# A change to a kernel

A Trainium2 kernel in raw Bass. Each change is traced through the code before it is run; then its result is given, and at the end why.

## The inputs

From the reference program:

~~~python
kernel_name = 'mk_sandwich_d1_jaxref_r8_d73b58'
~~~

The reference program's inputs, by name, type and shape:

~~~text
L0_attn_x: float32 [8, 1024, 128]
L0_attn_ln_w: float32 [2, 128]
L0_attn_ln_b: float32 [2, 128]
L0_attn_W_in: float32 [2, 128, 512]
L0_attn_b_in: float32 [2, 512]
L0_attn_conv_w: float32 [2, 256, 4]
L0_attn_conv_b: float32 [2, 256]
L0_attn_W_xproj: float32 [2, 256, 96]
L0_attn_W_dt: float32 [2, 64, 256]
L0_attn_b_dt: float32 [2, 256]
L0_attn_A_log: float32 [2, 256, 16]
L0_attn_D: float32 [2, 256]
L0_attn_W_out: float32 [2, 256, 128]
L0_attn_b_out: float32 [2, 128]
L0_attn_Wg: float32 [256, 128]
L0_attn_bg: float32 [128]
L0_attn_Wv: float32 [256, 128]
L0_attn_bv: float32 [128]
L0_ffn_router_w: float32 [128, 8]
L0_ffn_w1: float32 [8, 128, 512]
L0_ffn_b1: float32 [8, 512]
L0_ffn_w2: float32 [8, 512, 128]
L0_ffn_b2: float32 [8, 128]
L0_ffn_gamma: float32 [8, 128]
L0_ffn_beta: float32 [8, 128]
~~~

## The kernel

This version passes the check below. Parts that the changes do not touch are left out, as marked.

~~~python
from contextlib import ExitStack
import concourse.bass as bass
from concourse import mybir
F32 = mybir.dt.float32
F32R = mybir.dt.float32r
U32 = mybir.dt.uint32
ALU = mybir.AluOpType
ACT = mybir.ActivationFunctionType
P = 128
ROWS, STEPS, DM = 8, 1024, 128
DI, NS, RANK, TAPS = 256, 16, 64, 4
NH = DI // P
CH = 512
NCH = STEPS // CH
UNITS = 2 * NCH
CPG = P // NS
GPH = P // CPG
GROUPS = NH * GPH
SLOTS = UNITS * GROUPS
TILES = STEPS // P
PAD = TAPS - 1
HRING, XRING, DRING = 8, 8, 3
LAG = 4
EPS_IN, EPS_OUT = 1e-5, 1e-6
NE, FF = 8, 512
FT = FF // P
TC = 512
NTC = ROWS * STEPS // TC
TT = TC // P
class Signal:
    def __init__(self, ctx, nc, name, per):
        self.sem, self.per = ctx.enter_context(nc.semaphore(name)), per
    def at(self, row, count):
        value = row * self.per + count
        return max(value, 0) if isinstance(value, int) else value
def unit_of(u):
    return (0, u) if u < NCH else (1, 2 * NCH - 1 - u)
def group_of(g):
    half, j = divmod(g, GPH)
    tile, r = j % 4, j // 4
    jj = 4 * tile + r
    return half, jj, jj % 8, 2 * half + jj // 8, tile, r
def decay_buffer(s):
    if s >= DRING:
        return s % DRING, s - DRING
    return s, max(e for e in range(-DRING - 1, 0) if (SLOTS + e) % DRING == s)
AHEAD = [0] * 12 + [1, 2, 3, 4, 5, 5, 4, 3, 2, 1] + [0] * 10
def inputs_made(s):
    return range(s + 1 + AHEAD[(s - 1) % GROUPS], s + 2 + AHEAD[s % GROUPS])
def directed(ap, direction):
    return ap if direction == 0 else ap[:, ::-1]
def build(nc, x, ln_w, ln_b, W_in, b_in, conv_w, conv_b, W_xproj, W_dt, b_dt, A_log, Dp, W_out,
          b_out, Wg, bg, Wv, bv, router_w, w1, b1, w2, b2, gamma, beta, out):
    ctx = ExitStack()
    with ctx:
        x3_dram = nc.dram_tensor("x3_scratch", (ROWS * STEPS, DM), F32, kind="Internal").ap()
        ident = ctx.enter_context(nc.sbuf_tensor("ident", [P, P], F32))
        cols = ctx.enter_context(nc.sbuf_tensor("cols", [P, 124], F32))
        mhalf = ctx.enter_context(nc.sbuf_tensor("mhalf", [P, 8], F32))
# ... lines 60 to 64 left out
STACK_DMAS = 4 * 16
LOADS = 21 * 16
PREP_DVE = 39
C_LNW, C_LNB, C_BIN, C_CONVB, C_BDT, C_D, C_BOUT, C_BG, C_BV, C_B1, C_A = \
    0, 2, 4, 12, 16, 20, 24, 26, 27, 28, 60
def mamba(nc, ctx, ident, cols, mhalf, x, ln_w, ln_b, W_in, b_in, conv_w, conv_b, W_xproj, W_dt,
          b_dt, A_log, Dp, W_out, b_out, Wg, bg, Wv, bv, b1, x3_dram):
    def sb(name, shape, dt=F32):
        return ctx.enter_context(nc.sbuf_tensor(name, shape, dt))
    def pb(name, shape):
        return ctx.enter_context(nc.psum_tensor(name, shape, F32))
    def sig(name, per):
        return Signal(ctx, nc, name, per)
# ... lines 78 to 133 left out
    D = pb("D", [P, DRING, CH])
    U = pb("U", [P, 2, CH])
    Y = pb("Y", [P, CH])
    W = pb("W", [P, NH, CH])
# ... lines 138 to 144 left out
    sp_ticks, pool_ticks, dve_ticks = (sig(n, 0) for n in ("sp_ticks", "pool_ticks", "dve_ticks"))
# ... lines 146 to 213 left out
    def dram_row(view, b):
        return view[b] if isinstance(b, int) else view[bass.ds(b, 1), :, :, :].rearrange("o p t d -> (o p) t d")
# ... lines 216 to 218 left out
        def load(dst, src):
            sp.dma_start(dst, src).then_inc(loaded.sem, 16)
            load.n += 16
        load.n = 0
        for at, t in ((C_LNW, ln_w), (C_LNB, ln_b), (C_BIN, b_in), (C_CONVB, conv_b), (C_BDT, b_dt),
                      (C_D, Dp), (C_BOUT, b_out), (C_B1, b1)):
# ... lines 225 to 263 left out
        def load_residual(b):
            sp.dma_start(x3[:, :, :], dram_row(x_rows, b)).then_inc(xres_loaded.sem, 16)
# ... lines 266 to 336 left out
        def softplus_residue(b, u, half):
            pool.wait_ge(exp_ready.sem, exp_ready.at(b, u + 1))
            pool.wait_ge(back_ready.sem, back_ready.at(b, u + 1))
            nc.gpsimd.tensor_tensor(w1p[:, half, :], ex[:, half, :], w1p[:, half, :], ALU.subtract) \
                .then_inc(resid_ready.sem, 1)
# ... lines 342 to 347 left out
        def low_u(b, u, half):
            pool.wait_ge(uhi_ready.sem, uhi_ready.at(b, NH * u + half + 1))
            pool.wait_ge(ustack_loaded[half].sem, ustack_loaded[half].at(b, STACK_DMAS * u))
            nc.gpsimd.tensor_tensor(ulo[:, half, :], u2[:, half, :], uhi[:, half, :].bitcast(F32), ALU.subtract) \
                .then_inc(ulo_ready.sem, 1)
# ... lines 353 to 444 left out
        def evacuate_x2(b):
            act.wait_ge(x2_turned.sem, x2_turned.at(b, 1))
            act.wait_ge(z_mm.sem, z_mm.at(b, 0))
            nc.scalar.activation(x2T[:, PAD:PAD + STEPS], W[:, :, :].rearrange("p a t -> p (a t)"),
                                 ACT.Copy).then_inc(x2T_ready.sem, 1)
        def conv(b, u, half):
            d, _ = unit_of(u)
            act.wait_ge(xp_mm.sem, xp_mm.at(b, NH * u + half + 1))
            nc.scalar.activation(W[:, half, :], W[:, half, :], ACT.Identity,
                                 bias=cbias[:, 2 * d + half:2 * d + half + 1]).then_inc(conv_ready.sem, 1)
# ... lines 455 to 466 left out
        def tanh_z(b, u):
            act.wait_ge(z_ready.sem, z_ready.at(b, NH * (u + 1)))
            act.wait_ge(xp_ready.sem, xp_ready.at(b, NH * (u + 1)))
            nc.scalar.activation(th[:, :, :], W[:, :, :], ACT.Tanh, scale=0.5).then_inc(thz_ready.sem, 1)
        def take_dt(b, u):
            act.wait_ge(dt_mm.sem, dt_mm.at(b, u + 1))
            act.wait_ge(dp_mm.sem, dp_mm.at(b, NH * u))
            nc.scalar.activation(dtT[:, :], W[0:RANK, 0, :], ACT.Copy).then_inc(dt_ready.sem, 1)
        def take_b(b, u):
            act.wait_ge(b_mm.sem, b_mm.at(b, u + 1))
            act.wait_ge(dbx_ready.sem, dbx_ready.at(b, GROUPS * (u - 1)))
            nc.scalar.activation(Brep[:, u % 2, :], W[:, 0, :], ACT.Copy).then_inc(b_ready.sem, 1)
        def take_c(b, u):
            act.wait_ge(c_mm.sem, c_mm.at(b, u + 1))
            act.wait_ge(hc_ready.sem, hc_ready.at(b, GROUPS // 2 * (u - 1)))
            nc.scalar.activation(Crep[:, u % 2, :], W[:, 0, :], ACT.Copy).then_inc(c_ready.sem, 1)
# ... lines 483 to 490 left out
        def softplus_exp(b, u):
            act.wait_ge(abs_ready.sem, abs_ready.at(b, NH * (u + 1)))
            nc.scalar.activation(ex[:, :, :], ex[:, :, :], ACT.Exp, scale=-1.0).then_inc(exp_ready.sem, 1)
        def softplus_one(b, u):
            act.wait_ge(exp_ready.sem, exp_ready.at(b, u + 1))
            act.wait_ge(delta_ready.sem, delta_ready.at(b, NH * u))
            nc.scalar.activation(w1p[:, :, :], ex[:, :, :], ACT.Identity, bias=ones[:, 0:1]).then_inc(onep_ready.sem, 1)
        def softplus_back(b, u):
            act.wait_ge(onep_ready.sem, onep_ready.at(b, u + 1))
            nc.scalar.activation(w1p[:, :, :], w1p[:, :, :], ACT.Identity, bias=ones[:, 1:2]).then_inc(back_ready.sem, 1)
        def softplus_ln(b, u):
            act.wait_ge(u_ready.sem, u_ready.at(b, NH * u))
            act.wait_ge(dlo_ready.sem, dlo_ready.at(b, NH * u))
            nc.scalar.activation(lg[:, :, :], ex[:, :, :], ACT.Ln, bias=ones[:, 0:1]).then_inc(ln_ready.sem, 1)
        def split_delta(b, u, half):
            act.wait_ge(delta_ready.sem, delta_ready.at(b, NH * u + half + 1))
            act.wait_ge(dstack_loaded[half].sem, dstack_loaded[half].at(b, STACK_DMAS * u))
            nc.scalar.activation(dhi[:, half, :], lg[:, half, :], ACT.Copy).then_inc(dhi_ready.sem, 1)
        def split_u(b, u, half):
            act.wait_ge(u_ready.sem, u_ready.at(b, NH * u + half + 1))
            act.wait_ge(ustack_loaded[half].sem, ustack_loaded[half].at(b, STACK_DMAS * u))
            nc.scalar.activation(uhi[:, half, :], u2[:, half, :], ACT.Copy).then_inc(uhi_ready.sem, 1)
# ... lines 513 to 630 left out
    def _(dve):
        prep = made["prep_dve"].sem
        count = [0]
        def step(instruction):
            instruction.then_inc(prep, 1)
            count[0] += 1
            dve.wait_ge(prep, count[0])
# ... lines 638 to 690 left out
        def fix_edge(b, u, half):
            d, _ = unit_of(u)
            dve.wait_ge(conv_ready.sem, conv_ready.at(b, NH * u + half + 1))
            at = W[:, half, 0:3] if d == 0 else W[:, half, CH - 3:CH]
            nc.vector.tensor_tensor(at, at, edge[:, d, :, half], ALU.add).then_inc(edge_done.sem, 1)
# ... lines 696 to 707 left out
        def softplus_sum(b, u):
            dve.wait_ge(ln_ready.sem, ln_ready.at(b, u + 1))
            dve.wait_ge(relu_ready.sem, relu_ready.at(b, NH * (u + 1)))
            nc.vector.tensor_tensor(lg[:, :, :], lg[:, :, :], rl[:, :, :], ALU.add).then_inc(sp_sum.sem, 1)
# ... lines 712 to 754 left out
        def gated_sum(b, c):
            V = W[:, 1, :]
# ... lines 757 to 860 left out
        def turn(src, signal):
            for t in range(TILES):
                last = nc.tensor.transpose(W[:, t // 4, P * (t % 4):P * (t % 4) + P], src[:, t, :], ident[:, :])
            last.then_inc(signal.sem, 1)
        def turn_x2(b):
            pe.wait_ge(sz_ready.sem, sz_ready.at(b, 0))
            pe.wait_ge(x2_ready.sem, x2_ready.at(b, TILES))
            turn(tok, x2_turned)
# ... lines 869 to 919 left out
        def product_delta(b, u, half):
            d, _ = unit_of(u)
            pe.wait_ge(dt_ready.sem, dt_ready.at(b, u + 1))
            nc.tensor.matmul(W[:, half, :], Wdt[:, d, P * half:P * half + P], dtT[:, :],
                             start=True, stop=True).then_inc(dp_mm.sem, 1)
# ... lines 925 to 975 left out
        def turn_sum(b):
            pe.wait_ge(a4_ready.sem, a4_ready.at(b, NCH))
            turn(a4[:, :].rearrange("p (t d) -> p t d", d=DM), a4_turned)
# ... lines 979 to 1066 left out
def experts(nc, ctx, ident, cols, mhalf, router_w, w1, w2, b2, gamma, beta, x3_dram, out):
    def sb(name, shape, dt=F32):
        return ctx.enter_context(nc.sbuf_tensor(name, shape, dt))
    def sig(name, per):
        return Signal(ctx, nc, name, per)
    W1 = sb("W1", [P, NE, FF])
    W2 = sb("W2", [P, NE, FT, DM])
    w2mean = sb("w2mean", [P, NE, FT])
    gam = sb("gam", [P, NE, DM])
    router = sb("router", [P, NE])
    betad = sb("betad", [TT * NE, TT, DM])
    b2row = sb("b2row", [1, NE, DM])
    b2mean = sb("b2mean", [1, NE])
    ones1 = sb("ones1", [1, P])
    iota_i = sb("iota_i", [P, TT, NE], mybir.dt.int32)
    iota = sb("iota", [P, TT, NE])
    x3 = sb("x3c", [P, 2, TT, DM])
    xln = sb("xln", [P, 2, TT, DM])
    xlnT = sb("xlnT", [P, 2, TC])
    st = sb("st", [P, TT, 6])
    mv = sb("mv", [P, TT, 2])
    rs = sb("rs", [P, 2, TT])
# ... lines 1089 to 1095 left out
    gates = sb("gates", [P, 2, TT, NE])
    gT = sb("gT", [TT * NE, P])
    acc = sb("acc", [P, 2, TT, DM])
    hT = sb("hT", [P, 4, TC])
    sq = sb("sq", [P, 2, TT, DM])
    ssq = sb("ssq", [P, 2, TT])
    es = sb("es", [P, 2, 3, TT])
    wexp = sb("wexp", [P, 2, TT, DM])
# ... lines 1104 to 1106 left out
    Hb = ctx.enter_context(nc.psum_tensor("Hb", [P, 4, TC], F32))
    Ob = ctx.enter_context(nc.psum_tensor("Ob", [P, 2, TT, DM], F32))
    Ta = ctx.enter_context(nc.psum_tensor("Ta", [P, TC], F32))
    Tb = ctx.enter_context(nc.psum_tensor("Tb", [P, TC], F32))
    SMALL = (2 + TT) * 16
    JT = NE * FT
    sp_ticks, pool_ticks, dve_ticks = (sig(n, 0) for n in ("sp_ticks2", "pool_ticks2", "dve_ticks2"))
    small_loaded = sig("small_loaded", 0)
    w1_loaded = [sig(f"w1_{e}_loaded", 0) for e in range(NE)]
# ... lines 1116 to 1118 left out
    w2_centred = sig("w2_centred", 0)
    b2_step = sig("b2_step", 0)
    beta_zero = sig("beta_zero", 0)
    const2 = sig("const2", 0)
# ... lines 1123 to 1125 left out
    xln_ready = sig("xln_ready", TT)
    xln_turned = sig("xln_turned", 1)
    xlnT_ready = sig("xlnT_ready", 1)
    logits_mm = sig("logits_mm", 1)
    logits_ready = sig("logits_ready", 1)
    top_ready = sig("top_ready", TT)
    topi_ready = sig("topi_ready", TT)
# ... lines 1133 to 1141 left out
    acc_ready = sig("acc_ready", 1)
    h_mm = sig("h_mm", JT)
    gelu_ready = sig("gelu_ready", JT)
    o_mm = sig("o_mm", JT)
    res_ready = sig("res_ready", NE)
    ssq_ready = sig("ssq_ready", NE * TT)
    evar_ready = sig("evar_ready", NE)
    erstd_ready = sig("erstd_ready", NE)
    escale_ready = sig("escale_ready", NE)
    wexp_ready = sig("wexp_ready", NE * TT)
    acc_added = sig("acc_added", NE)
# ... lines 1153 to 1159 left out
    def at(view, c):
        return view[c] if isinstance(c, int) else view[bass.ds(c, 1), :, :, :].rearrange("o p t d -> (o p) t d")
    def chunks(eng, prepare, body):
        prepare(0, 0)
        body(0, 0, True, False)
        body(1, 1, True, True)
        with eng.Fori(1, NTC // 2 - 1) as pair:
            body(pair * 2, 0, True, True)
            body(pair * 2 + 1, 1, True, True)
        body(NTC - 2, 0, True, True)
        body(NTC - 1, 1, False, True)
    block = ctx.enter_context(nc.Block())
    @block.sync
    def _(sp):
        sp.dma_start(x3[:, 0], x3_v[0]).then_inc(x3c_loaded[0].sem, 16)
        sp.dma_start(router[:, :], router_w).then_inc(small_loaded.sem, 16)
        sp.dma_start(b2row[:, :, :], b2.rearrange("(o e) d -> o e d", o=1)).then_inc(b2_loaded.sem, 16)
        sp.dma_start(W1[:, 0, :], w1[0]).then_inc(w1_loaded[0].sem, 16)
        sp.dma_start(W2[:, 0], w2[0].rearrange("(f p) d -> p f d", p=P)).then_inc(w2_loaded[0].sem, 16)
        sp.dma_start(gam[:, :, :].rearrange("p e d -> p (e d)"),
                     gamma.rearrange("(o e) d -> o (e d)", o=1).to_broadcast([P, NE * DM])) \
            .then_inc(small_loaded.sem, 16)
        sp.wait_ge(beta_zero.sem, 1)
        for t in range(TT):
            sp.dma_start(betad[NE * t:NE * t + NE, t, :], beta).then_inc(small_loaded.sem, 16)
        for e in range(1, NE):
            sp.dma_start(W1[:, e, :], w1[e]).then_inc(w1_loaded[e].sem, 16)
            sp.dma_start(W2[:, e], w2[e].rearrange("(f p) d -> p f d", p=P)).then_inc(w2_loaded[e].sem, 16)
        def load_x3(c, p):
            sp.wait_ge(final_ready.sem, final_ready.at(c, -1))
            sp.sem_inc(sp_ticks.sem, 1)
            sp.dma_start(x3[:, p], at(x3_v, c)).then_inc(x3c_loaded[p].sem, 16)
        def store(c, p):
            sp.wait_ge(final_ready.sem, final_ready.at(c, 1))
            sp.sem_inc(sp_ticks.sem, 1)
            sp.dma_start(at(out_v, c), acc[:, p]).then_inc(stored[p].sem, 16)
        def body(c, p, has_next, has_last):
            if has_next:
                load_x3(c + 1, 1 - p)
            if has_last:
                store(c - 1, 1 - p)
        chunks(nc.sync, lambda c, p: None, body)
        store(NTC - 1, 1)
        for p in range(2):
            sp.wait_ge(stored[p].sem, stored[p].at(NTC, 0))
    @block.gpsimd
    def _(pool):
        nc.gpsimd.memset(betad[:, :, :], 0.0).then_inc(beta_zero.sem, 1)
        nc.gpsimd.memset(ones1[:, :], 1.0).then_inc(const2.sem, 1)
        nc.gpsimd.iota(iota_i[:, :, :], pattern=[[0, TT], [1, NE]], base=0, channel_multiplier=0) \
            .then_inc(const2.sem, 1)
        def rstd(var, ve, r, scale, eps, done, c):
            nc.gpsimd.tensor_scalar(ve, var, scale, eps, ALU.mult, ALU.add).then_inc(done.sem, 1)
            pool.wait_ge(done.sem, done.at(c, 1))
            nc.gpsimd.tensor_tensor(r, ve, mhalf[:, 0:TT], ALU.pow).then_inc(done.sem, 1)
        def prepare(c, p):
            pool.wait_ge(stats_done.sem, stats_done.at(c, 2 * TT))
            pool.sem_inc(pool_ticks.sem, 1)
            rstd(mv[:, :, 1], rs[:, 0, :], rs[:, 1, :], 1.0, EPS_IN, rstd_done, c)
        def body(c, p, has_next, has_last):
            for e in range(NE):
                q = e % 2
                pool.wait_ge(ssq_ready.sem, ssq_ready.at(c, TT * (e + 1)))
                pool.sem_inc(pool_ticks.sem, 1)
                nc.gpsimd.tensor_scalar(es[:, q, 0, :], ssq[:, q, :], 1.0 / DM, EPS_OUT, ALU.mult, ALU.add) \
                    .then_inc(evar_ready.sem, 1)
                pool.wait_ge(evar_ready.sem, evar_ready.at(c, e + 1))
                pool.wait_ge(escale_ready.sem, escale_ready.at(c, e - 1))
                nc.gpsimd.tensor_tensor(es[:, q, 1, :], es[:, q, 0, :], mhalf[:, 0:TT], ALU.pow) \
                    .then_inc(erstd_ready.sem, 1)
                pool.wait_ge(wexp_ready.sem, wexp_ready.at(c, TT * (e + 1)))
                if e == 0:
                    pool.wait_ge(acc_ready.sem, acc_ready.at(c, 1))
                pool.wait_ge(acc_added.sem, acc_added.at(c, e))
                nc.gpsimd.tensor_tensor(acc[:, p], acc[:, p], wexp[:, q], ALU.add).then_inc(acc_added.sem, 1)
                if e == 0 and has_last:
                    pool.wait_ge(stats2_done.sem, stats2_done.at(c - 1, 2 * TT))
                    pool.sem_inc(pool_ticks.sem, 1)
                    rstd(mv2[:, :, 1], rs2[:, 0, :], rs2[:, 1, :], 1.0, EPS_IN, rstd2_done, c - 1)
                if e == 2 and has_next:
                    prepare(c + 1, 1 - p)
        chunks(nc.gpsimd, prepare, body)
        pool.wait_ge(stats2_done.sem, stats2_done.at(NTC - 1, 2 * TT))
        rstd(mv2[:, :, 1], rs2[:, 0, :], rs2[:, 1, :], 1.0, EPS_IN, rstd2_done, NTC - 1)
    @block.scalar
    def _(act):
        def take_xlnT(c, p):
            act.wait_ge(xln_turned.sem, xln_turned.at(c, 1))
            act.wait_ge(h_mm.sem, h_mm.at(c, -JT))
            nc.scalar.activation(xlnT[:, p, :], Ta[:, :], ACT.Copy).then_inc(xlnT_ready.sem, 1)
        def gate_tanh(c, p):
            act.wait_ge(gap_ready.sem, gap_ready.at(c, 1))
            nc.scalar.activation(gap[:, :], gap[:, :], ACT.Tanh, scale=0.5).then_inc(gtanh_ready.sem, 1)
        def take_gT(c, p):
            act.wait_ge(gates_turned.sem, gates_turned.at(c, 1))
            act.wait_ge(beta_mm.sem, beta_mm.at(c, 0))
            nc.scalar.activation(gT[:, :], Tb[0:TT * NE, 128:256], ACT.Copy).then_inc(gT_ready.sem, 1)
        def take_beta(c, p):
            act.wait_ge(beta_mm.sem, beta_mm.at(c, 1))
            act.wait_ge(stored[p].sem, stored[p].at(c, -8 * p))
            nc.scalar.activation(acc[:, p].rearrange("p t d -> p (t d)"), Ta[:, :], ACT.Copy) \
                .then_inc(acc_ready.sem, 1)
        def prepare(c, p):
            take_xlnT(c, p)
            gate_tanh(c, p)
            take_gT(c, p)
            take_beta(c, p)
        def gelu(c, t):
            act.wait_ge(h_mm.sem, h_mm.at(c, t + 1))
            act.wait_ge(o_mm.sem, o_mm.at(c, t + 1 - 4))
            e, f = divmod(t, FT)
            at = C_B1 + FT * e + f
            nc.scalar.activation(hT[:, t % 4, :], Hb[:, t % 4, :], ACT.Gelu, bias=cols[:, at:at + 1]) \
                .then_inc(gelu_ready.sem, 1)
        def squares(c, e):
            q = e % 2
            act.wait_ge(res_ready.sem, res_ready.at(c, e + 1))
            act.wait_ge(evar_ready.sem, evar_ready.at(c, e - 1))
            act.wait_ge(ssq_ready.sem, ssq_ready.at(c, TT * (e - 1)))
            for i in range(TT):
                nc.scalar.activation(sq[:, q, i, :], Ob[:, q, i, :], ACT.Square, accum_out=ssq[:, q, i:i + 1]) \
                    .then_inc(ssq_ready.sem, 1)
        def body(c, p, has_next, has_last):
            for t in range(JT):
                e, f = divmod(t, FT)
                gelu(c, t)
                if f == 2 and e > 0:
                    squares(c, e - 1)
                if has_next:
                    if t == 18:
                        take_xlnT(c + 1, 1 - p)
                    if t == 26:
                        gate_tanh(c + 1, 1 - p)
                    if t == 29:
                        take_gT(c + 1, 1 - p)
                    if t == 31:
                        take_beta(c + 1, 1 - p)
            squares(c, NE - 1)
        chunks(nc.scalar, prepare, body)
    @block.vector
    def _(dve):
        dve.wait_ge(const2.sem, 2)
        nc.vector.tensor_copy(iota[:, :, :], iota_i[:, :, :]).then_inc(b2_step.sem, 1)
        dve.wait_ge(b2_loaded.sem, 16)
        nc.vector.reduce_sum(b2mean[:, :], b2row[:, :, :], axis=mybir.AxisListType.X).then_inc(b2_step.sem, 1)
        dve.wait_ge(b2_step.sem, 2)
        nc.vector.tensor_scalar(b2mean[:, :], b2mean[:, :], 1.0 / DM, None, ALU.mult).then_inc(b2_step.sem, 1)
        dve.wait_ge(b2_step.sem, 3)
        nc.vector.tensor_tensor(b2row[:, :, :], b2row[:, :, :],
                                b2mean[:, :].rearrange("p (e o) -> p e o", o=1).to_broadcast([1, NE, DM]),
                                ALU.subtract).then_inc(b2_step.sem, 1)
        def centre(e):
            dve.wait_ge(w2_loaded[e].sem, 16)
            m = w2mean[:, e, :]
            nc.vector.reduce_sum(m, W2[:, e], axis=mybir.AxisListType.X).then_inc(w2_summed.sem, 1)
            dve.wait_ge(w2_summed.sem, 2 * e + 1)
            nc.vector.tensor_scalar(m, m, 1.0 / DM, None, ALU.mult).then_inc(w2_summed.sem, 1)
            dve.wait_ge(w2_summed.sem, 2 * e + 2)
            nc.vector.tensor_tensor(W2[:, e], W2[:, e],
                                    m.rearrange("p (f o) -> p f o", o=1).to_broadcast([P, FT, DM]),
                                    ALU.subtract).then_inc(w2_centred.sem, 1)
        def norm(c, p):
            dve.wait_ge(x3c_loaded[p].sem, x3c_loaded[p].at(c, 16 - 8 * p))
            dve.wait_ge(rstd_done.sem, rstd_done.at(c, 0))
            dve.wait_ge(xln_ready.sem, xln_ready.at(c, 0))
            for t in range(TT):
                nc.vector.bn_stats(st[:, t, :], x3[:, p, t, :]).then_inc(stats_done.sem, 1)
            dve.wait_ge(stats_done.sem, stats_done.at(c, TT))
            dve.sem_inc(dve_ticks.sem, 1)
            for t in range(TT):
                nc.vector.bn_aggr(mv[:, t, :], st[:, t, :]).then_inc(stats_done.sem, 1)
        def make_xln(c, p):
            dve.wait_ge(rstd_done.sem, rstd_done.at(c, 2))
            dve.wait_ge(stats_done.sem, stats_done.at(c, 2 * TT))
            dve.wait_ge(res_ready.sem, res_ready.at(c, -NE))
            for t in range(TT):
                nc.vector.tensor_scalar(xln[:, p, t, :], x3[:, p, t, :], mv[:, t, 0:1], rs[:, 1, t:t + 1],
                                        ALU.subtract, ALU.mult).then_inc(xln_ready.sem, 1)
        def top2(c, p):
            dve.wait_ge(logits_mm.sem, logits_mm.at(c, 1))
            dve.wait_ge(topi_ready.sem, topi_ready.at(c, 0))
            nc.vector.tensor_copy(logits[:, :, :].rearrange("p t e -> p (t e)"), Tb[:, 0:TT * NE]) \
                .then_inc(logits_ready.sem, 1)
            dve.wait_ge(logits_ready.sem, logits_ready.at(c, 1))
            dve.sem_inc(dve_ticks.sem, 1)
            for t in range(TT):
                nc.vector.max(top[:, t, :], logits[:, t, :]).then_inc(top_ready.sem, 1)
            dve.wait_ge(top_ready.sem, top_ready.at(c, TT))
            dve.sem_inc(dve_ticks.sem, 1)
            for t in range(TT):
                nc.vector.max_index(topi[:, t, :], top[:, t, :], logits[:, t, :]).then_inc(topi_ready.sem, 1)
            dve.wait_ge(gw_ready.sem, gw_ready.at(c, 0))
            nc.vector.tensor_tensor(gap[:, :], top[:, :, 0], top[:, :, 1], ALU.subtract).then_inc(gap_ready.sem, 1)
            dve.wait_ge(topi_ready.sem, topi_ready.at(c, TT))
            dve.wait_ge(gates_ready.sem, gates_ready.at(c, 0))
            nc.vector.tensor_copy(topf[:, :, :], topi[:, :, 0:2]).then_inc(topf_ready.sem, 1)
            dve.wait_ge(topf_ready.sem, topf_ready.at(c, 1))
            for k in range(2):
                nc.vector.tensor_tensor(pick[:, k], iota[:, :, :],
                                        topf[:, :, k:k + 1].to_broadcast([P, TT, NE]), ALU.is_equal) \
                    .then_inc(pick_step.sem, 1)
        def make_gates(c, p):
            dve.wait_ge(gtanh_ready.sem, gtanh_ready.at(c, 1))
            nc.vector.tensor_scalar(gw[:, 0, :], gap[:, :], 0.5, 0.5, ALU.mult, ALU.add).then_inc(gw_ready.sem, 1)
            nc.vector.tensor_scalar(gw[:, 1, :], gap[:, :], -0.5, 0.5, ALU.mult, ALU.add).then_inc(gw_ready.sem, 1)
            dve.wait_ge(gw_ready.sem, gw_ready.at(c, 2))
            dve.wait_ge(pick_step.sem, pick_step.at(c, 2))
            for k in range(2):
                nc.vector.tensor_tensor(pick[:, k], pick[:, k],
                                        gw[:, k, :].rearrange("p (t o) -> p t o", o=1).to_broadcast([P, TT, NE]),
                                        ALU.mult).then_inc(pick_step.sem, 1)
            dve.wait_ge(pick_step.sem, pick_step.at(c, 4))
            dve.wait_ge(escale_ready.sem, escale_ready.at(c, -NE))
            dve.wait_ge(gates_turned.sem, gates_turned.at(c, -1))
            nc.vector.tensor_tensor(gates[:, p], pick[:, 0], pick[:, 1], ALU.add).then_inc(gates_ready.sem, 1)
        def add_residual(c, e, p):
            q = e % 2
            dve.wait_ge(o_mm.sem, o_mm.at(c, FT * (e + 1)))
            nc.vector.tensor_tensor(Ob[:, q], Ob[:, q], xln[:, p], ALU.add).then_inc(res_ready.sem, 1)
        def scale(c, e, p):
            q = e % 2
            dve.wait_ge(erstd_ready.sem, erstd_ready.at(c, e + 1))
            if e == 0:
                dve.wait_ge(gates_ready.sem, gates_ready.at(c, 1))
            nc.vector.tensor_tensor(es[:, q, 2, :], es[:, q, 1, :], gates[:, p, :, e], ALU.mult) \
                .then_inc(escale_ready.sem, 1)
            dve.wait_ge(escale_ready.sem, escale_ready.at(c, e + 1))
            dve.wait_ge(acc_added.sem, acc_added.at(c, e - 1))
            for t in range(TT):
                nc.vector.scalar_tensor_tensor(wexp[:, q, t, :], Ob[:, q, t, :], es[:, q, 2, t:t + 1],
                                               gam[:, e, :], ALU.mult, ALU.mult).then_inc(wexp_ready.sem, 1)
        def stats_last(c, p):
            dve.wait_ge(acc_added.sem, acc_added.at(c, NE))
            dve.wait_ge(rstd2_done.sem, rstd2_done.at(c, 0))
            dve.wait_ge(y_ready.sem, y_ready.at(c, 0))
            for t in range(TT):
                nc.vector.bn_stats(st2[:, t, :], acc[:, p, t, :]).then_inc(stats2_done.sem, 1)
            dve.wait_ge(stats2_done.sem, stats2_done.at(c, TT))
            dve.sem_inc(dve_ticks.sem, 1)
            for t in range(TT):
                nc.vector.bn_aggr(mv2[:, t, :], st2[:, t, :]).then_inc(stats2_done.sem, 1)
        def finish(c, p):
            dve.wait_ge(rstd2_done.sem, rstd2_done.at(c, 2))
            dve.wait_ge(stats2_done.sem, stats2_done.at(c, 2 * TT))
            for t in range(TT):
                nc.vector.tensor_scalar(acc[:, p, t, :], acc[:, p, t, :], mv2[:, t, 0:1], rs2[:, 1, t:t + 1],
                                        ALU.subtract, ALU.mult).then_inc(y_ready.sem, 1)
            dve.wait_ge(y_ready.sem, y_ready.at(c, TT))
            nc.vector.tensor_tensor(acc[:, p], acc[:, p], x3[:, p], ALU.add).then_inc(final_ready.sem, 1)
        def prepare(c, p):
            norm(c, p)
            make_xln(c, p)
            centre(0)
            top2(c, p)
            make_gates(c, p)
        def body(c, p, has_next, has_last):
            for e in range(NE):
                if isinstance(c, int) and c == 0 and e < NE - 1:
                    if e == 0:
                        centre(1)
                    if e + 2 < NE:
                        centre(e + 2)
                add_residual(c, e, p)
                if e > 0:
                    scale(c, e - 1, p)
                if e == 0 and has_last:
                    scale(c - 1, NE - 1, 1 - p)
                    stats_last(c - 1, 1 - p)
                if e == 1 and has_last:
                    finish(c - 1, 1 - p)
                if has_next:
                    if e == 2:
                        norm(c + 1, 1 - p)
                    if e == 3:
                        make_xln(c + 1, 1 - p)
                    if e == 5:
                        top2(c + 1, 1 - p)
                    if e == 6:
                        make_gates(c + 1, 1 - p)
        chunks(nc.vector, prepare, body)
        scale(NTC - 1, NE - 1, 1)
        stats_last(NTC - 1, 1)
        finish(NTC - 1, 1)
    @block.tensor
    def _(pe):
        def turn_xln(c, p):
            pe.wait_ge(xln_ready.sem, xln_ready.at(c, TT))
            pe.wait_ge(acc_ready.sem, acc_ready.at(c, 0))
            for t in range(TT):
                last = nc.tensor.transpose(Ta[:, P * t:P * t + P], xln[:, p, t, :], ident[:, :])
            last.then_inc(xln_turned.sem, 1)
        def route(c, p):
            pe.wait_ge(xlnT_ready.sem, xlnT_ready.at(c, 1))
            pe.wait_ge(gT_ready.sem, gT_ready.at(c, 0))
            for t in range(TT):
                last = nc.tensor.matmul(Tb[:, NE * t:NE * t + NE], xlnT[:, p, P * t:P * t + P], router[:, :],
                                        start=True, stop=True)
            last.then_inc(logits_mm.sem, 1)
        def turn_gates(c, p):
            pe.wait_ge(gates_ready.sem, gates_ready.at(c, 1))
            nc.tensor.transpose(Tb[0:TT * NE, 128:256], gates[:, p].rearrange("p t e -> p (t e)"), ident[:, :]) \
                .then_inc(gates_turned.sem, 1)
        def add_beta(c, p):
            pe.wait_ge(gT_ready.sem, gT_ready.at(c, 1))
            nc.tensor.matmul(Ta[:, :], gT[:, :], betad[:, :, :].rearrange("k t d -> k (t d)"),
                             start=True, stop=True).then_inc(beta_mm.sem, 1)
        def prepare(c, p):
            turn_xln(c, p)
            pe.wait_ge(small_loaded.sem, SMALL)
            route(c, p)
            turn_gates(c, p)
            add_beta(c, p)
        def hidden(c, t, p):
            e, f = divmod(t, FT)
            if isinstance(c, int) and c == 0 and f == 0:
                pe.wait_ge(w1_loaded[e].sem, 16)
            if t == 0:
                pe.wait_ge(xlnT_ready.sem, xlnT_ready.at(c, 1))
            pe.wait_ge(gelu_ready.sem, gelu_ready.at(c, t + 1 - 4))
            nc.tensor.matmul(Hb[:, t % 4, :], W1[:, e, P * f:P * f + P], xlnT[:, p, :], start=True, stop=True) \
                .then_inc(h_mm.sem, 1)
        def outputs(c, t, p):
            e, f = divmod(t, FT)
            q = e % 2
            if f == 0:
                if isinstance(c, int) and c == 0:
                    pe.wait_ge(w2_centred.sem, e + 1)
                    pe.wait_ge(b2_step.sem, 4)
                pe.wait_ge(wexp_ready.sem, wexp_ready.at(c, TT * (e - 1)))
                nc.tensor.matmul(Ob[:, q].rearrange("p t d -> p (t d)"), ones1[:, :],
                                 b2row[:, e:e + 1, :].to_broadcast([1, TT, DM]), start=True, stop=False,
                                 skip_group_check=True)
            pe.wait_ge(gelu_ready.sem, gelu_ready.at(c, t + 1))
            for i in range(TT):
                last = nc.tensor.matmul(Ob[:, q, i, :], hT[:, t % 4, P * i:P * i + P], W2[:, e, f, :],
                                        start=False, stop=(f == FT - 1), skip_group_check=True)
            last.then_inc(o_mm.sem, 1)
        def body(c, p, has_next, has_last):
            hidden(c, 0, p)
            hidden(c, 1, p)
            for t in range(JT):
                if t + 2 < JT:
                    hidden(c, t + 2, p)
                outputs(c, t, p)
                if has_next:
                    if t == 17:
                        turn_xln(c + 1, 1 - p)
                    if t == 20:
                        route(c + 1, 1 - p)
                    if t == 28:
                        turn_gates(c + 1, 1 - p)
                    if t == 30:
                        add_beta(c + 1, 1 - p)
        chunks(nc.tensor, prepare, body)
_INS = ['L0_attn_x', 'L0_attn_ln_w', 'L0_attn_ln_b', 'L0_attn_W_in', 'L0_attn_b_in', 'L0_attn_conv_w',
        'L0_attn_conv_b', 'L0_attn_W_xproj', 'L0_attn_W_dt', 'L0_attn_b_dt', 'L0_attn_A_log', 'L0_attn_D',
# ... lines 1516 to 1518 left out
def kernel(**inputs):
# ... lines 1520 to 1524 left out
    for name in _INS:
        a = np.ascontiguousarray(inputs[name])
        arrays[f"in_{name}"] = a
        args.append(nc.dram_tensor(f"in_{name}", a.shape, mybir.dt.from_np(a.dtype), kind="ExternalInput").ap())
    out = nc.dram_tensor("out_0", (ROWS, STEPS, DM), F32, kind="ExternalOutput").ap()
# ... lines 1530 to 1533 left out
~~~

## The check

Each version is built for the chip and then run in the instruction-level simulator with its race detector on. The run must end, and the outputs must be finite and agree with the reference within bounds. A version can fail by a data race, a semaphore race, a deadlock, NaN or inf, wrong values, a read of memory that it has not written, or a refusal by the build. The simulator fills memory that was never written with NaN and refuses most reads of bytes that still belong to an earlier tile.

## Change 1, to the kernel above

~~~diff
--- before.py
+++ after.py
@@ -1069,20 +1069,31 @@
         return ctx.enter_context(nc.sbuf_tensor(name, shape, dt))
     def sig(name, per):
         return Signal(ctx, nc, name, per)
+    HB = 4
+    LEAD = 3
     W1 = sb("W1", [P, NE, FF])
     W2 = sb("W2", [P, NE, FT, DM])
+    W1hi = sb("W1hi", [P, NE, FF], F32R)
+    W1lo = sb("W1lo", [P, NE, FF], F32R)
+    W2hi = sb("W2hi", [P, NE, FT, DM], F32R)
+    W2lo = sb("W2lo", [P, NE, FT, DM], F32R)
+    b2hi = sb("b2hi", [1, NE, DM], F32R)
+    b2lo = sb("b2lo", [1, NE, DM], F32R)
     w2mean = sb("w2mean", [P, NE, FT])
     gam = sb("gam", [P, NE, DM])
     router = sb("router", [P, NE])
     betad = sb("betad", [TT * NE, TT, DM])
     b2row = sb("b2row", [1, NE, DM])
     b2mean = sb("b2mean", [1, NE])
-    ones1 = sb("ones1", [1, P])
+    ones_f = sb("ones_f", [1, P])
+    ones1 = sb("ones1", [1, P], F32R)
     iota_i = sb("iota_i", [P, TT, NE], mybir.dt.int32)
     iota = sb("iota", [P, TT, NE])
     x3 = sb("x3c", [P, 2, TT, DM])
     xln = sb("xln", [P, 2, TT, DM])
-    xlnT = sb("xlnT", [P, 2, TC])
+    xlnT = sb("xlnT", [P, TC])
+    xhi = sb("xhi", [P, 2, TC], F32R)
+    xlo = sb("xlo", [P, 2, TC], F32R)
     st = sb("st", [P, TT, 6])
     mv = sb("mv", [P, TT, 2])
     rs = sb("rs", [P, 2, TT])
@@ -1096,7 +1107,9 @@
     gates = sb("gates", [P, 2, TT, NE])
     gT = sb("gT", [TT * NE, P])
     acc = sb("acc", [P, 2, TT, DM])
-    hT = sb("hT", [P, 4, TC])
+    hT = sb("hT", [P, HB, TC])
+    hhi = sb("hhi", [P, HB, TC], F32R)
+    hlo = sb("hlo", [P, HB, TC], F32R)
     sq = sb("sq", [P, 2, TT, DM])
     ssq = sb("ssq", [P, 2, TT])
     es = sb("es", [P, 2, 3, TT])
@@ -1126,6 +1139,14 @@
     xln_ready = sig("xln_ready", TT)
     xln_turned = sig("xln_turned", 1)
     xlnT_ready = sig("xlnT_ready", 1)
+    xhi_ready = sig("xhi_ready", 1)
+    xlo_ready = sig("xlo_ready", 1)
+    w1hi_ready = sig("w1hi_ready", 0)
+    w1lo_ready = sig("w1lo_ready", 0)
+    w2hi_ready = sig("w2hi_ready", 0)
+    w2lo_ready = sig("w2lo_ready", 0)
+    hhi_ready = [sig(f"hhi{k}_ready", JT // 2) for k in range(2)]
+    hlo_ready = sig("hlo_ready", JT)
     logits_mm = sig("logits_mm", 1)
     logits_ready = sig("logits_ready", 1)
     top_ready = sig("top_ready", TT)
@@ -1205,7 +1226,7 @@
     @block.gpsimd
     def _(pool):
         nc.gpsimd.memset(betad[:, :, :], 0.0).then_inc(beta_zero.sem, 1)
-        nc.gpsimd.memset(ones1[:, :], 1.0).then_inc(const2.sem, 1)
+        nc.gpsimd.memset(ones_f[:, :], 1.0).then_inc(const2.sem, 1)
         nc.gpsimd.iota(iota_i[:, :, :], pattern=[[0, TT], [1, NE]], base=0, channel_multiplier=0) \
             .then_inc(const2.sem, 1)
         def rstd(var, ve, r, scale, eps, done, c):
@@ -1216,37 +1237,59 @@
             pool.wait_ge(stats_done.sem, stats_done.at(c, 2 * TT))
             pool.sem_inc(pool_ticks.sem, 1)
             rstd(mv[:, :, 1], rs[:, 0, :], rs[:, 1, :], 1.0, EPS_IN, rstd_done, c)
+        def high(c, t):
+            pool.wait_ge(gelu_ready.sem, gelu_ready.at(c, t + 1))
+            pool.sem_inc(pool_ticks.sem, 1)
+            pool.wait_ge(o_mm.sem, o_mm.at(c, t + 1 - HB))
+            pool.sem_inc(pool_ticks.sem, 1)
+            nc.gpsimd.tensor_copy(hhi[:, t % HB, :], hT[:, t % HB, :]).then_inc(hhi_ready[0].sem, 1)
+        def rstd_expert(c, e):
+            q = e % 2
+            pool.wait_ge(ssq_ready.sem, ssq_ready.at(c, TT * (e + 1)))
+            pool.sem_inc(pool_ticks.sem, 1)
+            nc.gpsimd.tensor_scalar(es[:, q, 0, :], ssq[:, q, :], 1.0 / DM, EPS_OUT, ALU.mult, ALU.add) \
+                .then_inc(evar_ready.sem, 1)
+            pool.wait_ge(evar_ready.sem, evar_ready.at(c, e + 1))
+            pool.wait_ge(escale_ready.sem, escale_ready.at(c, e - 1))
+            nc.gpsimd.tensor_tensor(es[:, q, 1, :], es[:, q, 0, :], mhalf[:, 0:TT], ALU.pow) \
+                .then_inc(erstd_ready.sem, 1)
+        def accumulate(c, e, p):
+            pool.wait_ge(wexp_ready.sem, wexp_ready.at(c, TT * (e + 1)))
+            if e == 0:
+                pool.wait_ge(acc_ready.sem, acc_ready.at(c, 1))
+            pool.wait_ge(acc_added.sem, acc_added.at(c, e))
+            nc.gpsimd.tensor_tensor(acc[:, p], acc[:, p], wexp[:, e % 2], ALU.add).then_inc(acc_added.sem, 1)
         def body(c, p, has_next, has_last):
-            for e in range(NE):
-                q = e % 2
-                pool.wait_ge(ssq_ready.sem, ssq_ready.at(c, TT * (e + 1)))
-                pool.sem_inc(pool_ticks.sem, 1)
-                nc.gpsimd.tensor_scalar(es[:, q, 0, :], ssq[:, q, :], 1.0 / DM, EPS_OUT, ALU.mult, ALU.add) \
-                    .then_inc(evar_ready.sem, 1)
-                pool.wait_ge(evar_ready.sem, evar_ready.at(c, e + 1))
-                pool.wait_ge(escale_ready.sem, escale_ready.at(c, e - 1))
-                nc.gpsimd.tensor_tensor(es[:, q, 1, :], es[:, q, 0, :], mhalf[:, 0:TT], ALU.pow) \
-                    .then_inc(erstd_ready.sem, 1)
-                pool.wait_ge(wexp_ready.sem, wexp_ready.at(c, TT * (e + 1)))
-                if e == 0:
-                    pool.wait_ge(acc_ready.sem, acc_ready.at(c, 1))
-                pool.wait_ge(acc_added.sem, acc_added.at(c, e))
-                nc.gpsimd.tensor_tensor(acc[:, p], acc[:, p], wexp[:, q], ALU.add).then_inc(acc_added.sem, 1)
-                if e == 0 and has_last:
+            for t in range(0, JT, 2):
+                high(c, t)
+                if t % FT == 0 and t >= 8:
+                    rstd_expert(c, (t - 8) // FT)
+                elif t == 4 and has_last:
+                    rstd_expert(c - 1, NE - 1)
+                if t % FT == 2 and t >= 10:
+                    accumulate(c, (t - 10) // FT, p)
+                elif t == 6 and has_last:
+                    accumulate(c - 1, NE - 1, 1 - p)
+                if t == 10 and has_last:
                     pool.wait_ge(stats2_done.sem, stats2_done.at(c - 1, 2 * TT))
                     pool.sem_inc(pool_ticks.sem, 1)
                     rstd(mv2[:, :, 1], rs2[:, 0, :], rs2[:, 1, :], 1.0, EPS_IN, rstd2_done, c - 1)
-                if e == 2 and has_next:
+                if t == 18 and has_next:
                     prepare(c + 1, 1 - p)
         chunks(nc.gpsimd, prepare, body)
+        rstd_expert(NTC - 1, NE - 1)
+        accumulate(NTC - 1, NE - 1, 1)
         pool.wait_ge(stats2_done.sem, stats2_done.at(NTC - 1, 2 * TT))
         rstd(mv2[:, :, 1], rs2[:, 0, :], rs2[:, 1, :], 1.0, EPS_IN, rstd2_done, NTC - 1)
     @block.scalar
     def _(act):
         def take_xlnT(c, p):
             act.wait_ge(xln_turned.sem, xln_turned.at(c, 1))
+            act.wait_ge(logits_mm.sem, logits_mm.at(c, 0))
+            act.wait_ge(xlo_ready.sem, xlo_ready.at(c, 0))
+            nc.scalar.activation(xlnT[:, :], Ta[:, :], ACT.Copy).then_inc(xlnT_ready.sem, 1)
             act.wait_ge(h_mm.sem, h_mm.at(c, -JT))
-            nc.scalar.activation(xlnT[:, p, :], Ta[:, :], ACT.Copy).then_inc(xlnT_ready.sem, 1)
+            nc.scalar.activation(xhi[:, p, :], Ta[:, :], ACT.Copy).then_inc(xhi_ready.sem, 1)
         def gate_tanh(c, p):
             act.wait_ge(gap_ready.sem, gap_ready.at(c, 1))
             nc.scalar.activation(gap[:, :], gap[:, :], ACT.Tanh, scale=0.5).then_inc(gtanh_ready.sem, 1)
@@ -1262,15 +1305,17 @@
         def prepare(c, p):
             take_xlnT(c, p)
             gate_tanh(c, p)
-            take_gT(c, p)
-            take_beta(c, p)
         def gelu(c, t):
             act.wait_ge(h_mm.sem, h_mm.at(c, t + 1))
-            act.wait_ge(o_mm.sem, o_mm.at(c, t + 1 - 4))
+            act.wait_ge(hlo_ready.sem, hlo_ready.at(c, t + 1 - HB))
             e, f = divmod(t, FT)
-            at = C_B1 + FT * e + f
-            nc.scalar.activation(hT[:, t % 4, :], Hb[:, t % 4, :], ACT.Gelu, bias=cols[:, at:at + 1]) \
+            bias = cols[:, C_B1 + FT * e + f:C_B1 + FT * e + f + 1]
+            nc.scalar.activation(hT[:, t % HB, :], Hb[:, t % HB, :], ACT.Gelu, bias=bias) \
                 .then_inc(gelu_ready.sem, 1)
+            if t % 2:
+                act.wait_ge(o_mm.sem, o_mm.at(c, t + 1 - HB))
+                nc.scalar.activation(hhi[:, t % HB, :], Hb[:, t % HB, :], ACT.Gelu, bias=bias) \
+                    .then_inc(hhi_ready[1].sem, 1)
         def squares(c, e):
             q = e % 2
             act.wait_ge(res_ready.sem, res_ready.at(c, e + 1))
@@ -1281,21 +1326,28 @@
                     .then_inc(ssq_ready.sem, 1)
         def body(c, p, has_next, has_last):
             for t in range(JT):
-                e, f = divmod(t, FT)
                 gelu(c, t)
-                if f == 2 and e > 0:
-                    squares(c, e - 1)
-                if has_next:
-                    if t == 18:
-                        take_xlnT(c + 1, 1 - p)
-                    if t == 26:
-                        gate_tanh(c + 1, 1 - p)
-                    if t == 29:
-                        take_gT(c + 1, 1 - p)
-                    if t == 31:
-                        take_beta(c + 1, 1 - p)
-            squares(c, NE - 1)
+                if t % FT == 3 and t >= 7:
+                    squares(c, (t - 7) // FT)
+                elif t == 3 and has_last:
+                    squares(c - 1, NE - 1)
+                if t == 0:
+                    take_gT(c, p)
+                if t == 6:
+                    take_beta(c, p)
+                if t == 24 and has_next:
+                    take_xlnT(c + 1, 1 - p)
+                if t == 29 and has_next:
+                    gate_tanh(c + 1, 1 - p)
+        def high_weights(e):
+            act.wait_ge(w1_loaded[e].sem, 16)
+            nc.scalar.activation(W1hi[:, e, :], W1[:, e, :], ACT.Copy).then_inc(w1hi_ready.sem, 1)
+            act.wait_ge(w2_centred.sem, e + 1)
+            nc.scalar.activation(W2hi[:, e], W2[:, e], ACT.Copy).then_inc(w2hi_ready.sem, 1)
+        for e in range(NE):
+            high_weights(e)
         chunks(nc.scalar, prepare, body)
+        squares(NTC - 1, NE - 1)
     @block.vector
     def _(dve):
         dve.wait_ge(const2.sem, 2)
@@ -1308,6 +1360,20 @@
         nc.vector.tensor_tensor(b2row[:, :, :], b2row[:, :, :],
                                 b2mean[:, :].rearrange("p (e o) -> p e o", o=1).to_broadcast([1, NE, DM]),
                                 ALU.subtract).then_inc(b2_step.sem, 1)
+        dve.wait_ge(const2.sem, 2)
+        nc.vector.tensor_copy(ones1[:, :], ones_f[:, :]).then_inc(b2_step.sem, 1)
+        dve.wait_ge(b2_step.sem, 5)
+        nc.vector.tensor_copy(b2hi[:, :, :], b2row[:, :, :]).then_inc(b2_step.sem, 1)
+        dve.wait_ge(b2_step.sem, 6)
+        nc.vector.tensor_tensor(b2lo[:, :, :], b2row[:, :, :], b2hi[:, :, :].bitcast(F32), ALU.subtract) \
+            .then_inc(b2_step.sem, 1)
+        def low_weights(e):
+            dve.wait_ge(w1hi_ready.sem, e + 1)
+            nc.vector.tensor_tensor(W1lo[:, e, :], W1[:, e, :], W1hi[:, e, :].bitcast(F32), ALU.subtract) \
+                .then_inc(w1lo_ready.sem, 1)
+            dve.wait_ge(w2hi_ready.sem, e + 1)
+            nc.vector.tensor_tensor(W2lo[:, e], W2[:, e], W2hi[:, e].bitcast(F32), ALU.subtract) \
+                .then_inc(w2lo_ready.sem, 1)
         def centre(e):
             dve.wait_ge(w2_loaded[e].sem, 16)
             m = w2mean[:, e, :]
@@ -1335,6 +1401,17 @@
             for t in range(TT):
                 nc.vector.tensor_scalar(xln[:, p, t, :], x3[:, p, t, :], mv[:, t, 0:1], rs[:, 1, t:t + 1],
                                         ALU.subtract, ALU.mult).then_inc(xln_ready.sem, 1)
+        def low_x(c, p):
+            dve.wait_ge(xhi_ready.sem, xhi_ready.at(c, 1))
+            dve.wait_ge(h_mm.sem, h_mm.at(c, -JT))
+            nc.vector.tensor_tensor(xlo[:, p, :], Ta[:, :], xhi[:, p, :].bitcast(F32), ALU.subtract) \
+                .then_inc(xlo_ready.sem, 1)
+        def low(c, t):
+            dve.wait_ge(hhi_ready[t % 2].sem, hhi_ready[t % 2].at(c, t // 2 + 1))
+            dve.wait_ge(gelu_ready.sem, gelu_ready.at(c, t + 1))
+            dve.wait_ge(o_mm.sem, o_mm.at(c, t + 1 - HB))
+            nc.vector.tensor_tensor(hlo[:, t % HB, :], hT[:, t % HB, :], hhi[:, t % HB, :].bitcast(F32),
+                                    ALU.subtract).then_inc(hlo_ready.sem, 1)
         def top2(c, p):
             dve.wait_ge(logits_mm.sem, logits_mm.at(c, 1))
             dve.wait_ge(topi_ready.sem, topi_ready.at(c, 0))
@@ -1409,34 +1486,41 @@
         def prepare(c, p):
             norm(c, p)
             make_xln(c, p)
-            centre(0)
+            low_x(c, p)
             top2(c, p)
             make_gates(c, p)
         def body(c, p, has_next, has_last):
-            for e in range(NE):
-                if isinstance(c, int) and c == 0 and e < NE - 1:
-                    if e == 0:
-                        centre(1)
-                    if e + 2 < NE:
-                        centre(e + 2)
-                add_residual(c, e, p)
-                if e > 0:
-                    scale(c, e - 1, p)
-                if e == 0 and has_last:
+            for t in range(JT):
+                low(c, t)
+                if t % FT == 2 and t >= 6:
+                    add_residual(c, (t - 6) // FT, p)
+                elif t == 2 and has_last:
+                    add_residual(c - 1, NE - 1, 1 - p)
+                if t % FT == 1 and t >= 9:
+                    scale(c, (t - 9) // FT, p)
+                elif t == 5 and has_last:
                     scale(c - 1, NE - 1, 1 - p)
-                    stats_last(c - 1, 1 - p)
-                if e == 1 and has_last:
-                    finish(c - 1, 1 - p)
+                if has_last:
+                    if t == 8:
+                        stats_last(c - 1, 1 - p)
+                    if t == 12:
+                        finish(c - 1, 1 - p)
                 if has_next:
-                    if e == 2:
+                    if t == 16:
                         norm(c + 1, 1 - p)
-                    if e == 3:
+                    if t == 20:
                         make_xln(c + 1, 1 - p)
-                    if e == 5:
+                    if t == 24:
+                        low_x(c + 1, 1 - p)
+                    if t == 26:
                         top2(c + 1, 1 - p)
-                    if e == 6:
+                    if t == 30:
                         make_gates(c + 1, 1 - p)
+        for e in range(NE):
+            centre(e)
+            low_weights(e)
         chunks(nc.vector, prepare, body)
+        add_residual(NTC - 1, NE - 1, 1)
         scale(NTC - 1, NE - 1, 1)
         stats_last(NTC - 1, 1)
         finish(NTC - 1, 1)
@@ -1452,7 +1536,7 @@
             pe.wait_ge(xlnT_ready.sem, xlnT_ready.at(c, 1))
             pe.wait_ge(gT_ready.sem, gT_ready.at(c, 0))
             for t in range(TT):
-                last = nc.tensor.matmul(Tb[:, NE * t:NE * t + NE], xlnT[:, p, P * t:P * t + P], router[:, :],
+                last = nc.tensor.matmul(Tb[:, NE * t:NE * t + NE], xlnT[:, P * t:P * t + P], router[:, :],
                                         start=True, stop=True)
             last.then_inc(logits_mm.sem, 1)
         def turn_gates(c, p):
@@ -1467,49 +1551,59 @@
             turn_xln(c, p)
             pe.wait_ge(small_loaded.sem, SMALL)
             route(c, p)
+            for t in range(LEAD):
+                hidden(c, t, p)
             turn_gates(c, p)
-            add_beta(c, p)
         def hidden(c, t, p):
             e, f = divmod(t, FT)
             if isinstance(c, int) and c == 0 and f == 0:
-                pe.wait_ge(w1_loaded[e].sem, 16)
+                pe.wait_ge(w1hi_ready.sem, e + 1)
+                pe.wait_ge(w1lo_ready.sem, e + 1)
             if t == 0:
-                pe.wait_ge(xlnT_ready.sem, xlnT_ready.at(c, 1))
-            pe.wait_ge(gelu_ready.sem, gelu_ready.at(c, t + 1 - 4))
-            nc.tensor.matmul(Hb[:, t % 4, :], W1[:, e, P * f:P * f + P], xlnT[:, p, :], start=True, stop=True) \
-                .then_inc(h_mm.sem, 1)
+                pe.wait_ge(xlo_ready.sem, xlo_ready.at(c, 1))
+                pe.wait_ge(xhi_ready.sem, xhi_ready.at(c, 1))
+            pe.wait_ge(gelu_ready.sem, gelu_ready.at(c, t + 1 - HB))
+            if t % 2:
+                pe.wait_ge(hhi_ready[1].sem, hhi_ready[1].at(c, (t - HB) // 2 + 1))
+            for k, (w, xx) in enumerate(((W1hi, xhi), (W1hi, xlo), (W1lo, xhi))):
+                last = nc.tensor.matmul(Hb[:, t % HB, :], w[:, e, P * f:P * f + P], xx[:, p, :],
+                                        start=(k == 0), stop=(k == 2))
+            last.then_inc(h_mm.sem, 1)
         def outputs(c, t, p):
             e, f = divmod(t, FT)
             q = e % 2
             if f == 0:
                 if isinstance(c, int) and c == 0:
-                    pe.wait_ge(w2_centred.sem, e + 1)
-                    pe.wait_ge(b2_step.sem, 4)
+                    pe.wait_ge(w2hi_ready.sem, e + 1)
+                    pe.wait_ge(w2lo_ready.sem, e + 1)
+                    pe.wait_ge(b2_step.sem, 7)
                 pe.wait_ge(wexp_ready.sem, wexp_ready.at(c, TT * (e - 1)))
-                nc.tensor.matmul(Ob[:, q].rearrange("p t d -> p (t d)"), ones1[:, :],
-                                 b2row[:, e:e + 1, :].to_broadcast([1, TT, DM]), start=True, stop=False,
-                                 skip_group_check=True)
-            pe.wait_ge(gelu_ready.sem, gelu_ready.at(c, t + 1))
+                for k, b2part in enumerate((b2hi, b2lo)):
+                    nc.tensor.matmul(Ob[:, q].rearrange("p t d -> p (t d)"), ones1[:, :],
+                                     b2part[:, e:e + 1, :].to_broadcast([1, TT, DM]), start=(k == 0), stop=False,
+                                     skip_group_check=True)
+            pe.wait_ge(hlo_ready.sem, hlo_ready.at(c, t + 1))
             for i in range(TT):
-                last = nc.tensor.matmul(Ob[:, q, i, :], hT[:, t % 4, P * i:P * i + P], W2[:, e, f, :],
-                                        start=False, stop=(f == FT - 1), skip_group_check=True)
+                for k, (h, w) in enumerate(((hhi, W2hi), (hhi, W2lo), (hlo, W2hi))):
+                    last = nc.tensor.matmul(Ob[:, q, i, :], h[:, t % HB, P * i:P * i + P], w[:, e, f, :],
+                                            start=False, stop=(f == FT - 1 and k == 2), skip_group_check=True)
             last.then_inc(o_mm.sem, 1)
         def body(c, p, has_next, has_last):
-            hidden(c, 0, p)
-            hidden(c, 1, p)
             for t in range(JT):
-                if t + 2 < JT:
-                    hidden(c, t + 2, p)
+                if t + LEAD < JT:
+                    hidden(c, t + LEAD, p)
+                elif has_next:
+                    hidden(c + 1, t + LEAD - JT, 1 - p)
                 outputs(c, t, p)
+                if t == 1:
+                    add_beta(c, p)
                 if has_next:
-                    if t == 17:
+                    if t == 20:
                         turn_xln(c + 1, 1 - p)
-                    if t == 20:
+                    if t == 23:
                         route(c + 1, 1 - p)
-                    if t == 28:
+                    if t == 29:
                         turn_gates(c + 1, 1 - p)
-                    if t == 30:
-                        add_beta(c + 1, 1 - p)
         chunks(nc.tensor, prepare, body)
 _INS = ['L0_attn_x', 'L0_attn_ln_w', 'L0_attn_ln_b', 'L0_attn_W_in', 'L0_attn_b_in', 'L0_attn_conv_w',
         'L0_attn_conv_b', 'L0_attn_W_xproj', 'L0_attn_W_dt', 'L0_attn_b_dt', 'L0_attn_A_log', 'L0_attn_D',
~~~

### Trace

1. Diff by hunk.
- Allocation: adds `W1hi/W1lo/W2hi/W2lo`, `b2hi/b2lo`, `ones_f`, `xhi/xlo`, `hhi/hlo`; `ones1` becomes F32R; `xlnT` loses its second buffer.
- Semaphores: adds `xhi_ready`, `xlo_ready`, four weight signals, two `hhi_ready`, `hlo_ready`.
- Pool: memset moves to `ones_f`; `high` is new; the expert loop becomes a `t` loop that calls `rstd_expert` and `accumulate`.
- ACT: `take_xlnT` writes `xlnT` and `xhi`; odd `gelu` also writes `hhi`; `squares`, `take_gT`, `take_beta` move; `high_weights` is added.
- DVE: `b2_step` goes to 7; `low_weights`, `low_x`, `low` are added; `add_residual`, `scale` and the tail move.
- PE: three-product matmuls, `LEAD = 3`, `hidden` runs into the next chunk, and `turn_*`, `route`, `add_beta` move.

2. Space. The growth is four 16 KiB weight halves, 8 KiB for the b2 halves, 16 KiB for `hhi/hlo`, and 8 KiB for `xhi/xlo` less 2 KiB for `xlnT`, plus 0.5 KiB: about 94.5 KiB. The printed older buffers are near 75 KiB. The Trainium skill's SBUF page gives about 208 KiB usable, so the total near 170 KiB fits with a wide margin.

3. Are the F32R operands written under that dtype before they are read? `ones1` comes from `tensor_copy(ones1, ones_f)` after `const2 >= 2`, `b2_step` 5; `b2hi` is 6, `b2lo` is 7, and PE waits 7. `W1hi/W2hi` come from ACT, `W1lo/W2lo` from DVE, and PE waits `e + 1` on each. Every split tensor is declared F32R, and its writer targets that tensor. The subtractions read it with `.bitcast(F32)`, the form the unchanged code uses on `uhi`. No illegal operand is visible.

4. Start-up order. ACT runs `high_weights(0..7)`, waiting `w2_centred >= e + 1`; DVE runs `centre(e)` and then `low_weights(e)`, which waits `w1hi_ready >= e + 1`. ACT issues the `W1hi` copy before its `w2_centred` wait, and DVE centres before it waits on ACT. No cycle. PE's `prepare(0,0)` does `hidden(0,0..2)`, which waits `xlo_ready >= 1`; DVE's `low_x(0)` follows `xhi_ready`, which follows `turn_xln`. This closes.

5. Is `Ta` overwritten while DVE still reads it? `low_x(c)` reads it after `xhi_ready`, hence after both ACT reads. `add_beta(c)` is issued on PE after `hidden(c,0)`, which waited `xlo_ready.at(c, 1)`. `turn_xln(c+1)` waits `acc_ready.at(c+1, 0)`, which is `take_beta(c)`. The Trainium skill's PSUM page asks for a guard per bank, and these waits give it.

6. `Hb` and `hhi` reuse. `hidden(c,t)` waits for the gelu of `t - 4`; odd `t` also waits `hhi_ready[1].at(c, (t-4)//2 + 1)`. At t=5 that is 1, the increment of t=1. At t=1 it is 16c-1, the increment of t=29 in the previous chunk. The `hT` rewrite waits for `hlo_ready` of `t - 4`, and `low` itself waited for `hhi`. The slots are guarded.

7. Expert schedule, counted by hand for JT=32, FT=4.
- DVE `add_residual`: `t % 4 == 2 and t >= 6` gives t=6..30, so e=0..6; e=7 is at t=2 of the next chunk. Complete.
- ACT `squares`: t=7..31 gives e=0..6; e=7 is at t=3 of the next. Complete.
- Pool `rstd_expert`: `t % FT == 0 and t >= 8` over even t gives 8,12,16,20,24,28, so e=0..5. `elif t == 4 and has_last` gives `NE - 1` = 7.
- Pool `accumulate`: 10,14,...,30 gives e=0..5, then t=6 gives 7.
- DVE `scale`: `t % FT == 1 and t >= 9` gives 9,13,17,21,25,29, so e=0..5; t=5 gives 7.
Is expert 6 handled elsewhere? It would fall at t=32, 33 and 34, that is at t=0, 1 and 2 of the next chunk. There the first branch fails on `t >= 8`, `t >= 9` and `t >= 10`, and the `elif` names only 4, 5 and 6. The tail calls only `NE - 1`. Expert 6 is never normalised, scaled or added.

8. Consequence for semaphores. After chunk 0, `wexp_ready` stands at 6 * TT = 24, `erstd_ready` at 6, `acc_added` at 6. Within chunk 0, `outputs(0,28)` (e=7) waits `wexp_ready.at(0, 4*6)` = 24, which is met. `hidden(1,0..2)` go out at t=29..31, and `turn_gates(1)` needs `make_gates(1)` at DVE t=30, whose `escale_ready.at(1,-8)` is 0. Chunk 0's PE loop therefore ends.

9. In `body(1)`, PE issues `hidden(1,3)` and then `outputs(1,0)`, with e=0: `wexp_ready.at(1, TT * (0 - 1))` = 32 - 4 = 28. The count is 24. The only next increment is DVE's `scale(0,7)` at t=5 of body 1. DVE must first pass `low(1,4)`, which needs `gelu_ready.at(1,5)`, hence `h_mm` of t=4. PE issues `hidden(1,4)` only at its t=1, after the blocked `outputs(1,0)`. This is a cycle.

10. Would `scale(0,7)` pass if reached? It waits `erstd_ready.at(0, 8)` = 8, but seven increments could exist by then. `stats_last(0)` waits `acc_added.at(0, 8)`, and `accumulate(0,7)` waits `acc_added >= 7` with the count at 6. Each of these is unsatisfiable too, so no schedule escapes.

11. Is the steady schedule within a chunk sound up to there? `outputs(8)` waits for `scale(0)` at DVE t=9. `low(9)` needs `hidden(9)`, issued at PE t=6, and `o_mm` 6. Pool `rstd_expert(0)` at t=8 needs `squares(0)` at ACT t=7. No earlier stop there. At t=23 `route(1)` needs ACT's t=24, whose `hidden(24)` went out at t=21. This closes.

12. Weighing. The missing expert would also spoil values, but the run cannot reach an output store. The stop at `outputs(1,0)` is certain on every schedule, and no race in chunk 0 was found in the printed lines. Forecast: the engines block at the start of chunk 1 and the run deadlocks.

Verdict before the run: it deadlocks (chance of passing: 2 in 100).

### Result

The version deadlocked.

~~~text
DeadlockException: Deadlock detected!
simulate(): machine quiescent with 40 timeline(s) still parked — deadlock:
  core 0 I-11280: parked on SemWait { wait: SyncWait { sync_type: semaphore, id: 250, ant_name: Some("final_ready"), wait_mode: sem_ge_imm, wait_value: Some(1), wait_reg: None }, receive_overhead_ns: 0 }
  core 0 I-11503: parked on SemWait { wait: SyncWait { sync_type: semaphore, id: 238, ant_name: Some("gelu_ready"), wait_mode: sem_ge_imm, wait_value: Some(37), wait_reg: None }, receive_overhead_ns: 8 }
  core 0 I-12717: parked on SemWait { wait: SyncWait { sync_type: semaphore, id: 237, ant_name: Some("h_mm"), wait_mode: sem_ge_imm, wait_value: Some(37), wait_reg: None }, receive_overhead_ns: 4 }
  core 0 I-14321: parked on SemWait { wait: SyncWait { sync_type: semaphore, id: 220, ant_name: Some("hhi0_ready"), wait_mode: sem_ge_imm, wait_value: Some(19), wait_reg: None }, receive_overhead_ns: 11 }
  core 0 I-16681: parked on SemWait { wait: SyncWait { sync_type: semaphore, id: 245, ant_name: Some("wexp_ready"), wait_mode: sem_ge_imm, wait_value: Some(28), wait_reg: None }, receive_overhead_ns: 29 }
[cut]
~~~

## Why change 1 failed

Another version passed the same check. Against the failing version:

~~~diff
--- before.py
+++ after.py
@@ -1264,12 +1264,12 @@
                 high(c, t)
                 if t % FT == 0 and t >= 8:
                     rstd_expert(c, (t - 8) // FT)
-                elif t == 4 and has_last:
-                    rstd_expert(c - 1, NE - 1)
+                elif t in (0, 4) and has_last:
+                    rstd_expert(c - 1, NE - 2 + t // FT)
                 if t % FT == 2 and t >= 10:
                     accumulate(c, (t - 10) // FT, p)
-                elif t == 6 and has_last:
-                    accumulate(c - 1, NE - 1, 1 - p)
+                elif t in (2, 6) and has_last:
+                    accumulate(c - 1, NE - 2 + t // FT, 1 - p)
                 if t == 10 and has_last:
                     pool.wait_ge(stats2_done.sem, stats2_done.at(c - 1, 2 * TT))
                     pool.sem_inc(pool_ticks.sem, 1)
@@ -1277,8 +1277,9 @@
                 if t == 18 and has_next:
                     prepare(c + 1, 1 - p)
         chunks(nc.gpsimd, prepare, body)
-        rstd_expert(NTC - 1, NE - 1)
-        accumulate(NTC - 1, NE - 1, 1)
+        for e in (NE - 2, NE - 1):
+            rstd_expert(NTC - 1, e)
+            accumulate(NTC - 1, e, 1)
         pool.wait_ge(stats2_done.sem, stats2_done.at(NTC - 1, 2 * TT))
         rstd(mv2[:, :, 1], rs2[:, 0, :], rs2[:, 1, :], 1.0, EPS_IN, rstd2_done, NTC - 1)
     @block.scalar
@@ -1498,8 +1499,8 @@
                     add_residual(c - 1, NE - 1, 1 - p)
                 if t % FT == 1 and t >= 9:
                     scale(c, (t - 9) // FT, p)
-                elif t == 5 and has_last:
-                    scale(c - 1, NE - 1, 1 - p)
+                elif t in (1, 5) and has_last:
+                    scale(c - 1, NE - 2 + t // FT, 1 - p)
                 if has_last:
                     if t == 8:
                         stats_last(c - 1, 1 - p)
@@ -1520,6 +1521,7 @@
             centre(e)
             low_weights(e)
         chunks(nc.vector, prepare, body)
+        scale(NTC - 1, NE - 2, 1)
         add_residual(NTC - 1, NE - 1, 1)
         scale(NTC - 1, NE - 1, 1)
         stats_last(NTC - 1, 1)
~~~

The software pipeline never schedules expert 6. The in-chunk branches run `scale` at t=9 to 29, `rstd_expert` at 8 to 28 and `accumulate` at 10 to 30, each covering e=0..5. The carry-over branches and the tail name only `NE - 1`. Chunk 0 therefore leaves `wexp_ready` at 6·4=24.

PE's `outputs(1,0)` waits `wexp_ready.at(1, -TT)` = 32−4 = 28, the value printed for I-16681. PE is in order and has issued only up to `hidden(1,3)`, so `h_mm` stops at 36. ACT waits 37 in `gelu(1,4)`, Pool waits `gelu_ready` 37 in `high(1,4)`, and DVE waits `hhi0_ready` 16+3=19 in `low(1,4)`. DVE is then short of `scale(0,7)` at t=5. SP waits for `final_ready` 1 in `load_x3(2, 0)`, which its `body(1)` issues before `store(0, 0)`.

The repair's `t in (0, 4)`, `(1, 5)`, `(2, 6)` with `NE - 2 + t // FT`, and the two tails, give expert 6 its place. `scale(0,6)` at t=1 raises `wexp_ready` to 28, and DVE reaches it using only `hidden(1,0)` and `hidden(1,1)`, issued in chunk 0. This is a cure. The counts come from the code, and the debugging page lists unsatisfiable semaphore waits as a hang cause, so a chip would hang too (not run).

The trace in hindsight. Steps 7 to 9 decided it: the missing expert 6, then 24 against 28. The printed waits on 28 and 37 match step 9's picture.

Step 10 is false in "seven increments could exist": `rstd_expert(0,7)` would raise `evar_ready` only from 6 to 7 and then park on `evar_ready.at(0, 8)` = 8, so `erstd_ready` stays at 6. Its conclusion, that the wait for 8 cannot be met, still holds.

The lost expert sum that steps 7 and 12 name is restored in the passing version. The result, with PE parked in chunk 1, also confirms step 11's claim of no earlier stop.

To carry over. When a loop over experts is turned into a skewed pipeline, list the indices each in-loop branch, carry-over branch and tail covers, and check that each stage covers every index once. Then compare the totals with the waits of the next iteration's first trips.
